# Start-up phase: x staging buffers, weight load order, and Vector engine ordering around the degree count

A Trainium2 kernel in raw Bass, reviewed for correctness before it was run.

## The reference

~~~python
import numpy as np
import jax
import jax.numpy as jnp
def _softmax(x, axis=-1):
    return jax.nn.softmax(x, axis=axis)
def _gelu(x):
    return jax.nn.gelu(x, approximate=True)
def _silu(x):
    return jax.nn.silu(x)
def _sigmoid(x):
    return jax.nn.sigmoid(x)
def _layernorm(x, axis=-1, eps=1e-05):
    m = jnp.mean(x, axis=axis, keepdims=True)
    v = jnp.var(x, axis=axis, keepdims=True)
    return (x - m) / jnp.sqrt(v + eps)
def _scatter_add(tgt, idx, src, axis=0):
    return tgt.at[idx].add(src)
def _segment_sum(src, seg, n):
    return jax.ops.segment_sum(src, seg, n)
kernel_name = 'mk_gnn_resnorm_d2_gnn_r8_6c278c'
def setup_inputs(seed: int=0):
    np.random.seed(seed)
    _w = jnp.asarray
    def _rec_inputs():
        import jax
        import jax.numpy as jnp
        _gk = jax.random.key(seed)
        x = -0.0002117 + 1 * jax.random.normal(jax.random.fold_in(_gk, 1), (6250, 512), jnp.float32)
        _s = jax.random.randint(jax.random.fold_in(_gk, 2), (50000,), 0, 6250, jnp.int32)
        _d = jax.random.randint(jax.random.fold_in(_gk, 3), (50000,), 0, 6250, jnp.int32)
        _loop = jnp.arange(6250, dtype=jnp.int32)
        src = jnp.concatenate([_s, _d, _loop])
        dst = jnp.concatenate([_d, _s, _loop])
        _o = jnp.argsort(dst, stable=True)
        src = src[_o]
        dst = dst[_o]
        return (x, src, dst)
    x, src, dst = _rec_inputs()
    def _L0_gnn_setup():
        import jax, jax.numpy as jnp
        import numpy as np
        N_NODES = 6250
        N_EDGES = 50000
        D = 512
        SELF_LOOP_W = 2.0
        def _gcn_layer(x, W, b, src, dst, n_nodes):
            h = x @ W
            ones = jnp.ones(src.shape[0], dtype=h.dtype)
            deg = jax.ops.segment_sum(ones, dst, num_segments=n_nodes) + SELF_LOOP_W
            dinv = jnp.where(deg > 0, jax.lax.rsqrt(deg), 0.0)
            norm = dinv[src] * dinv[dst]
            msgs = h[src] * norm[:, None]
            agg = jax.ops.segment_sum(msgs, dst, num_segments=n_nodes)
            agg = agg + h * (SELF_LOOP_W * dinv * dinv)[:, None]
            return agg + b
        key = jax.random.key(seed)
        k0, k1, k2, k3 = jax.random.split(key, 4)
        t_rep = jax.random.normal(k0, (N_NODES, D), dtype=jnp.float32)
        edge_index = jax.random.randint(k1, (2, N_EDGES), 0, N_NODES, dtype=jnp.int64)
        W1 = jax.random.normal(k2, (D, D), dtype=jnp.float32) / np.sqrt(D).astype(np.float32)
        b1 = jnp.zeros((D,), jnp.float32)
        W2 = jax.random.normal(k3, (D, D), dtype=jnp.float32) / np.sqrt(D).astype(np.float32)
        b2 = jnp.zeros((D,), jnp.float32)
        return {'t_rep': t_rep, 'edge_index': edge_index, 'W1': W1, 'b1': b1, 'W2': W2, 'b2': b2}
    _L0_gnn_all = _L0_gnn_setup()
    _L0_gnn_in = {k: v for k, v in _L0_gnn_all.items() if k in ('W1', 'b1', 'W2', 'b2')}
    del _L0_gnn_all
    def _L1_gnn_setup():
        import jax, jax.numpy as jnp
        import numpy as np
        N_NODES = 6250
        key = jax.random.key(seed)
        ks = jax.random.split(key, 5)
        d_in, d_out = (512, 512)
        n_edges = 100000
        x = jax.random.normal(ks[0], (N_NODES, d_in), dtype=jnp.float32)
        edge_index = jax.random.randint(ks[1], (2, n_edges), 0, N_NODES, dtype=jnp.int64)
        s = 1.0 / np.sqrt(d_in)
        W_l = jax.random.uniform(ks[2], (d_out, d_in), dtype=jnp.float32, minval=-s, maxval=s)
        b_l = jax.random.uniform(ks[3], (d_out,), dtype=jnp.float32, minval=-s, maxval=s)
        W_r = jax.random.uniform(ks[4], (d_out, d_in), dtype=jnp.float32, minval=-s, maxval=s)
        return {'x': x, 'edge_index': edge_index, 'W_l': W_l, 'b_l': b_l, 'W_r': W_r}
    _L1_gnn_all = _L1_gnn_setup()
    _L1_gnn_in = {k: v for k, v in _L1_gnn_all.items() if k in ('W_l', 'b_l', 'W_r')}
    del _L1_gnn_all
    return {'x': x, 'src': src, 'dst': dst, 'L0_gnn_W1': _L0_gnn_in['W1'], 'L0_gnn_b1': _L0_gnn_in['b1'], 'L0_gnn_W2': _L0_gnn_in['W2'], 'L0_gnn_b2': _L0_gnn_in['b2'], 'L1_gnn_W_l': _L1_gnn_in['W_l'], 'L1_gnn_b_l': _L1_gnn_in['b_l'], 'L1_gnn_W_r': _L1_gnn_in['W_r']}
def reference(x, src, dst, L0_gnn_W1, L0_gnn_b1, L0_gnn_W2, L0_gnn_b2, L1_gnn_W_l, L1_gnn_b_l, L1_gnn_W_r):
    import jax
    import jax.numpy as jnp
    def _L0_gnn_ref(t_rep, edge_index, W1, b1, W2, b2):
        import jax, jax.numpy as jnp
        import numpy as np
        N_NODES = 6250
        N_EDGES = 50000
        D = 512
        SELF_LOOP_W = 2.0
        def _gcn_layer(x, W, b, src, dst, n_nodes):
            h = x @ W
            ones = jnp.ones(src.shape[0], dtype=h.dtype)
            deg = jax.ops.segment_sum(ones, dst, num_segments=n_nodes) + SELF_LOOP_W
            dinv = jnp.where(deg > 0, jax.lax.rsqrt(deg), 0.0)
            norm = dinv[src] * dinv[dst]
            msgs = h[src] * norm[:, None]
            agg = jax.ops.segment_sum(msgs, dst, num_segments=n_nodes)
            agg = agg + h * (SELF_LOOP_W * dinv * dinv)[:, None]
            return agg + b
        src, dst = (edge_index[0], edge_index[1])
        x = _gcn_layer(t_rep, W1, b1, src, dst, N_NODES)
        x = jax.nn.relu(x)
        x = _gcn_layer(x, W2, b2, src, dst, N_NODES)
        x = jax.nn.relu(x)
        return x
    def _L1_gnn_ref(x, edge_index, W_l, b_l, W_r):
        import jax, jax.numpy as jnp
        import numpy as np
        N_NODES = 6250
        x_l = x @ W_l.T + b_l
        src, dst = (edge_index[0], edge_index[1])
        agg = jax.ops.segment_sum(x_l[src], dst, num_segments=N_NODES)
        deg = jax.ops.segment_sum(jnp.ones_like(src, dtype=x.dtype), dst, num_segments=N_NODES)
        out_l = agg / jnp.maximum(deg, 1.0)[:, None]
        out_r = x @ W_r.T
        return out_l + out_r
    edge_index = jnp.stack([src, dst])
    x = _layernorm(x + _L0_gnn_ref(x, edge_index, L0_gnn_W1, L0_gnn_b1, L0_gnn_W2, L0_gnn_b2), axis=-1)
    x = _layernorm(x + _L1_gnn_ref(x, edge_index, L1_gnn_W_l, L1_gnn_b_l, L1_gnn_W_r), axis=-1)
    return x
_drawn_inputs = setup_inputs
def setup_inputs(seed=0):
    import zlib
    import numpy as np
    out = dict(_drawn_inputs(seed))
    spreads = {'L0_gnn_b1': (0.0, 0.1), 'L0_gnn_b2': (0.0, 0.1)}
    factors = {'L1_gnn_b_l': 2.739}
    for name, (base, spread) in spreads.items():
        noise = np.random.default_rng([zlib.crc32(name.encode()), seed]).standard_normal(out[name].shape)
        drawn = base * np.exp(spread * noise) if base else spread * noise
        out[name] = jnp.asarray(drawn.astype(out[name].dtype))
    for name, factor in factors.items():
        out[name] = (out[name] * factor).astype(out[name].dtype)
    return out
~~~

## The kernel before

This version passed the check below.

Parts that the change does not touch are left out, as marked.

~~~python
from contextlib import ExitStack
import concourse.bass as bass
from concourse import mybir
P = 128
D = 512
KD = D // P
CHUNKS = 4
GROUP = CHUNKS * P
SLOTS = 8
BODY = SLOTS * CHUNKS
SPLIT = 4
STAGE = 8
NEXTS = 2
COUNT = 16
LAG = 4
PE_LAG = 2
SUMS = 4
MINE = 4
RES = 4
EPS = 1e-5
SELF_LOOP_W = 2.0
def gnn_program(nc, n_nodes, x, src, dst, dst_groups, w1, b1, w2, b2, wl, bl, wr, out):
# ... lines 23 to 26 left out
    ALU = mybir.AluOpType
    ACT = mybir.ActivationFunctionType
    AX = mybir.AxisListType
    TILES = -(-n_nodes // P)
    ROWS = TILES * P
    GROUPS = dst_groups.shape[0]
    BODIES = GROUPS // SLOTS
    COLS = GROUPS * CHUNKS
    HALVES = -(-GROUPS // P)
    GROWS = GROUPS // HALVES
    LAST = TILES - 1
    assert n_nodes % P and GROUPS > SLOTS
    assert GROWS * HALVES == GROUPS and BODIES * SLOTS == GROUPS and TILES >= 6
    table = [nc.dram_tensor(f"table{n}", (ROWS, D), fp32, kind="Internal").ap() for n in range(3)]
    raw_dram = nc.dram_tensor("raw_ranges", (2, GROUPS), i32, kind="Internal").ap()
    range_dram = nc.dram_tensor("ranges_dram", (1, 2 * GROUPS + 1), i32, kind="Internal").ap()
    ctx = ExitStack()
    with ctx:
        def sb(name, shape, dt):
            return ctx.enter_context(nc.sbuf_tensor(name, shape, dt))
        def pb(name, shape, dt=fp32):
            return ctx.enter_context(nc.psum_tensor(name, shape, dt))
        def sem(name):
            return ctx.enter_context(nc.semaphore(name))
# ... lines 51 to 65 left out
        dst_rel = sb("dst_rel", [P, COLS], fp32)
        src_slot = sb("src_slot", [P, SLOTS, CHUNKS], i32)
        window = sb("window", [P, 2 * P], bf16)
        ident = sb("ident", [P, P], fp32)
        twice = sb("twice", [P, P], fp32)
        zeros = sb("zeros", [P, P], bf16)
        span = sb("span", [P, 1], fp32)
        degree = sb("degree", [P, TILES], fp32)
        dinv = sb("dinv", [P, TILES], fp32)
        rmean = sb("rmean", [P, TILES], fp32)
        share = sb("share", [P, TILES], fp32)
        stats = sb("stats", [P, 6], fp32)
        moment = sb("moment", [P, 2], fp32)
        moments = sb("moments", [P, RES, 2], fp32)
        std = sb("std", [P, RES], fp32)
        rstd = sb("rstd", [P, RES], fp32)
        eps = sb("eps", [P, 1], fp32)
        unit = sb("unit", [P, 1], fp32)
        mean_term = sb("mean_term", [P, RES], fp32)
        ranges = sb("ranges", [1, 2 * GROUPS + 2], i32)
        rows_flat = rows[:, :, :].rearrange("p s f -> p (s f)")
        at = [0]
        def early(width, dt, size=4):
            a = at[0]
            at[0] = a + -(-width * size // 4)
            v = rows_flat[:, a:at[0]]
            return v if dt == fp32 else v.bitcast(dt)
        dst_g = early(HALVES * GROUP, i32).rearrange("p (a e) -> p a e", a=HALVES)
        dst_c = early(COLS, i32)
        dst_bits = early(COLS, i32)
        node_in_tile = early(COLS, fp32)
        tile_of = early(COLS, fp32)
        node_hot = [early(COUNT * P, bf16, 2).rearrange("p (c n) -> p c n", c=COUNT) for _ in range(2)]
        offset = [early(COUNT * TILES, bf16, 2).rearrange("p (c n) -> p c n", c=COUNT) for _ in range(2)]
        tile_hot = [early(COUNT * TILES, bf16, 2).rearrange("p (c n) -> p c n", c=COUNT) for _ in range(2)]
        assert at[0] <= SLOTS * CHUNKS * D
        z_flat = z[:, :, :].rearrange("p a f -> p (a f)")
        raw_i = z_flat[0:1, 0:2 * GROUPS].bitcast(i32)
        raw_f = z_flat[0:1, 2 * GROUPS:4 * GROUPS]
        assert 4 * GROUPS <= RES * D
        group_range = pair[:, 0, 0:2 * HALVES].bitcast(i32).rearrange("p (m a) -> p m a", m=2)
        range_i = pair[:, 1, 0:2 * HALVES].bitcast(i32).rearrange("p (m a) -> p m a", m=2)
        masked_f = agg_sb[0:1, 0:2 * GROUPS + 1] if 2 * GROUPS + 1 <= D else None
        masked_i = aggT[0:1, 0:2 * GROUPS + 1].bitcast(i32)
        steps_f = bias[0:1, 0:GROUPS]
# ... lines 111 to 119 left out
        prod_ps = pb("prod_ps", [P, 2, D])
        count_ps = turn2_ps[:, 0:TILES]
        consts_made = sem("consts_made")
        edges_loaded = sem("edges_loaded")
# ... lines 124 to 130 left out
        lo_loaded = sem("lo_loaded")
        dve_chain = sem("dve_chain")
        passed = sem("passed")
        digits_made = sem("digits_made")
        node_hot_made = sem("node_hot_made")
        offset_made = sem("offset_made")
        squared = sem("squared")
        tile_hot_made = sem("tile_hot_made")
        hots_counted = sem("hots_counted")
        counted = sem("counted")
        degree_made = sem("degree_made")
        root_made = sem("root_made")
        x_loaded = [sem(f"x_loaded{n}") for n in range(8)]
        scaled = sem("scaled")
        rel_made = sem("rel_made")
        weights_loaded = [sem(f"weights_loaded{n}") for n in range(3)]
        own_weights_made = sem("own_weights_made")
        bias_loaded = [sem(f"bias_loaded{n}") for n in range(3)]
        stage_stored = sem("stage_stored")
        table_stored = [sem(f"table_stored{n}") for n in range(4)]
        src_loaded = [sem(f"src_loaded{s}") for s in range(SLOTS)]
        gathered = [sem(f"gathered{s}") for s in range(SLOTS)]
        hi_made = sem("hi_made")
        lo_made = sem("lo_made")
        onehot_made = sem("onehot_made")
        split_free = sem("split_free")
        agg_done = [sem(f"agg_done{n}") for n in range(3)]
        agg_taken = [sem(f"agg_taken{n}") for n in range(3)]
        own_taken = sem("own_taken")
        mine_loaded = [sem(f"mine_loaded{n}") for n in range(3)]
        onehot_next_made = sem("onehot_next_made")
# ... lines 162 to 170 left out
        tiles = []
        scale_of = [dinv, dinv, rmean]
        stored_to = [table[1], table[2], out]
        def passes_of(eng):
            return eng.value_load(ranges[0:1, 2 * GROUPS:2 * GROUPS + 1], min_val=1, max_val=TILES)
        def stand_alone(eng):
            eng.sem_inc(passed, 1)
        def as_tile(eng, value):
            tile = eng.alloc_register(f"tile{len(tiles)}")
            tiles.append(tile)
            eng.reg_mov(tile, value)
            return eng.snap(tile, min_val=0, max_val=LAST)
# ... lines 183 to 187 left out
            return as_tile(eng, t + k)
        def back(eng, t, k):
            if isinstance(t, int):
                return t - k
            tile = eng.alloc_register(f"tile{len(tiles)}")
            tiles.append(tile)
            eng.reg_alu(tile, eng.snap(t - k), 0, ALU.max)
            return eng.snap(tile, min_val=0, max_val=LAST)
        in_rows = rows[:, :, :].rearrange("p s (c f) -> p (s c) f", f=D)
        used = -(-at[0] // D)
        pieces = []
        first = 0
        for size, place, after in ((STAGE, stage, "nothing"), (MINE, mine, "nothing"),
                                   (SLOTS * CHUNKS - used, in_rows[:, used:, :], "nothing"),
                                   (used, in_rows, "degrees"), (STAGE, stage, "stage")):
            last = min(first + size, TILES)
            for a in range(first, last, 9):
                b = min(a + 9, last)
                pieces.append((a, b, place[:, a - first:b - first, :], after))
            first = last
        assert len(pieces) <= 8 and last == TILES
        def compare(eng, to, width, digit, at_chunk, op):
            return eng.tensor_tensor(
                to[:, :, :],
                window[:, 0:width].rearrange("p (o n) -> p o n", o=1).to_broadcast([P, COUNT, width]),
                digit[:, bass.ds(at_chunk, COUNT)].rearrange("p (c o) -> p c o", o=1).to_broadcast([P, COUNT, width]),
                op)
        def load_piece(eng, n):
            a, b, place, _ = pieces[n]
            eng.dma_start(place, x[a * P:b * P, :].rearrange("(t p) f -> p t f", p=P)).then_inc(x_loaded[n], 16)
        block = ctx.enter_context(nc.Block())
        @block.sync
        def _(sp):
            sp.dma_start(dst_g[0:GROWS], dst_groups.rearrange("(a p) e -> p a e", p=GROWS)).then_inc(group_rows_loaded, 16)
            sp.dma_start(dst_c, dst).then_inc(edges_loaded, 16)
            for s in range(SLOTS):
                sp.dma_start(src_slot[:, s, :], src[:, s * CHUNKS:(s + 1) * CHUNKS]).then_inc(src_loaded[s], 16)
            sp.wait_ge(raw_made, 1)
            sp.dma_start(raw_dram.rearrange("m (a p) -> p m a", p=GROWS), range_i[0:GROWS],
                         allow_slow_non_contiguous=True).then_inc(raw_stored, 16)
            sp.wait_ge(raw_stored, 16)
            sp.dma_start(raw_i, raw_dram.rearrange("m (o g) -> o (m g)", o=1)).then_inc(raw_loaded, 16)
            sp.wait_ge(masked_made, 1)
            sp.dma_start(range_dram, masked_i).then_inc(masked_stored, 16)
            sp.wait_ge(masked_stored, 16)
            sp.dma_start(ranges[0:1, 0:2 * GROUPS + 1], range_dram).then_inc(ranges_loaded, 16)
            sp.dma_start(lo_raw[:, 0:GROUPS], range_dram[0:1, 0:GROUPS].to_broadcast([P, GROUPS]))\
              .then_inc(lo_loaded, 16)
            sp.dma_start(lo_raw[:, GROUPS:GROUPS + 1], range_dram[0:1, 2 * GROUPS:2 * GROUPS + 1].to_broadcast([P, 1]))\
              .then_inc(lo_loaded, 16)
            for n, (_, _, _, after) in enumerate(pieces):
                if after == "nothing":
                    load_piece(sp, n)
            sp.dma_start(weight_a[:, :, :], w1.rearrange("(k p) n -> p k n", p=P)).then_inc(weights_loaded[0], 16)
            sp.dma_start(weight_b[:, :, :], w2.rearrange("(k p) n -> p k n", p=P)).then_inc(weights_loaded[1], 16)
            sp.wait_ge(counted, 1)
            sp.wait_ge(rel_made, 1)
            sp.dma_start(bias[0:1, :], b1).then_inc(bias_loaded[0], 16)
            for n, (_, _, _, after) in enumerate(pieces):
                if after == "degrees":
                    load_piece(sp, n)
            for n, (_, _, _, after) in enumerate(pieces):
                if after == "stage":
                    sp.wait_ge(stage_stored, 16)
                    load_piece(sp, n)
            sp.wait_ge(ranges_loaded, 16)
            passes = passes_of(sp)
            for layer in range(3):
                if layer == 1:
                    sp.wait_ge(prod_done[0], TILES)
                    sp.dma_start(bias[0:1, :], b2).then_inc(bias_loaded[1], 16)
                    sp.dma_start(weight_a[:, :, :], wl.rearrange("(k p) n -> p k n", p=P))\
                      .then_inc(weights_loaded[2], 16)
                if layer == 2:
                    sp.wait_ge(prod_done[1], TILES)
                    sp.dma_start(bias[:, :], bl.to_broadcast([P, D])).then_inc(bias_loaded[2], 16)
                    sp.dma_start(weight_b[:, :, :], wr.rearrange("(k p) n -> p k n", p=P))\
                      .then_inc(weights_loaded[2], 16)
                base = sp.snap(passes * (layer * BODIES))
                with sp.Fori(0, passes) as r:
                    with sp.Fori(0, BODIES) as i:
                        n = sp.snap(base + r * BODIES + i + 1)
                        for s in range(SLOTS):
                            sp.wait_ge(gathered[s], n * (16 * CHUNKS))
                            sp.dma_start(src_slot[:, s, :], src[:, bass.ds(i * BODY + BODY + s * CHUNKS, CHUNKS)])\
                              .then_inc(src_loaded[s], 16)
            for s in range(SLOTS):
# ... lines 275 to 277 left out
        def _(pool):
            pool.iota(window[:, :], pattern=[[1, 2 * P]], base=0, channel_multiplier=0,
                      allow_small_or_imprecise_dtypes=True).then_inc(consts_made, 1)
            pool.memset(zeros[:, :], 0.0).then_inc(consts_made, 1)
            pool.memset(eps[:, :], EPS).then_inc(consts_made, 1)
            pool.memset(unit[:, :], 1.0).then_inc(consts_made, 1)
            pool.memset(ones[:, :], 1.0).then_inc(consts_made, 1)
            pool.memset(ident[:, :], 0.0).then_inc(consts_made, 1)
            pool.memset(twice[:, :], 0.0).then_inc(consts_made, 1)
            pool.wait_ge(consts_made, 7)
            for m, v in ((ident, 1.0), (twice, SELF_LOOP_W)):
                pool.affine_select(out=m[:, :], in_=m[:, :], compare_op=ALU.not_equal, fill=v, base=0,
                                   pattern=[[-1, P]], channel_multiplier=1).then_inc(consts_made, 1)
            pool.wait_ge(digits_made, 1)
            with pool.Fori(0, COLS // (2 * COUNT)) as i:
                for s in range(2):
                    pool.wait_ge(hots_counted, i * 2 + (s + 1))
                    stand_alone(pool)
                    compare(pool, offset[s], TILES, tile_of, (i * 2 + s) * COUNT, ALU.subtract).then_inc(offset_made, 1)
            pool.wait_ge(ranges_loaded, 16)
            passes = passes_of(pool)
            for layer in range(3):
                if layer == 0:
                    pool.wait_ge(stage_stored, 16)
                pool.wait_ge(table_stored[layer], 16 * (len(pieces) - 1 if layer == 0 else TILES + RES))
                base = pool.snap(passes * (layer * BODIES))
                with pool.Fori(0, passes) as r:
                    with pool.Fori(0, BODIES) as i:
                        n = pool.snap(base + r * BODIES + i)
                        for s in range(SLOTS):
                            pool.wait_ge(src_loaded[s], n * 16 + 16)
                            pool.wait_ge(lo_made, n * SLOTS + (s + 1))
                            stand_alone(pool)
                            for c in range(CHUNKS):
                                pool.indirect_dma_start(
                                    rows[:, s, c * D:(c + 1) * D], None, table[layer],
                                    bass.IndirectOffsetOnAxis(ap=src_slot[:, s, c:c + 1], axis=0))\
                                    .then_inc(gathered[s], 16)
        @block.scalar
        def _(act):
            act.wait_ge(consts_made, 9)
            with act.Fori(0, COLS // (2 * COUNT)) as i:
                for s in range(2):
                    act.wait_ge(offset_made, i * 2 + (s + 1))
                    act.activation(offset[s], offset[s], ACT.Square).then_inc(squared, 1)
                    act.wait_ge(squared, i * 2 + (s + 1))
                    act.activation(tile_hot[s], offset[s], ACT.Relu, bias=unit[:, 0:1], scale=-1.0)\
                       .then_inc(tile_hot_made, 1)
            act.wait_ge(degree_made, 1)
            act.activation(degree[:, :], degree[:, :], ACT.Sqrt).then_inc(root_made, 1)
            for n, (a, b, place, _) in enumerate(pieces):
                act.wait_ge(scaled, n + 1)
                act.dma_start(table[0][a * P:b * P, :].rearrange("(t p) f -> p t f", p=P), place)\
                   .then_inc(stage_stored if n == 0 else table_stored[0], 16)
            act.wait_ge(ranges_loaded, 16)
            passes = passes_of(act)
            seen = act.alloc_register("act_seen")
            for layer in range(3):
                normed = layer > 0
                def take_sums(t):
                    act.wait_ge(turned[layer], t + 1)
                    if layer == 2:
                        act.wait_ge(mine_loaded[layer], t * 16 + 16)
                        act.activation(pair[:, 0, :], mine[:, bass.ds(t % MINE, 1), :], ACT.Copy).then_inc(own_taken, 1)
                    act.wait_ge(agg_done[layer], t + 1)
                    act.activation(agg_sb[:, :], agg_ps[:, bass.ds(t % SUMS, 1), :], ACT.Identity,
# ... lines 344 to 349 left out
                def relu_first(k):
                    act.wait_ge(prod_done[layer], k + 1)
                    act.wait_ge(table_stored[layer + 1], k * 16 + 16)
                    act.activation(z[:, bass.ds(k % RES, 1), :], prod_ps[:, bass.ds(k % 2, 1), :], ACT.Relu,
                                   scale=dinv[:, bass.ds(k, 1)]).then_inc(prod_free[layer], 1)
                def take_root(k):
                    act.wait_ge(stats_made[layer], k + 1)
                    slot = bass.ds(k % RES, 1)
                    act.activation(std[:, slot], moments[:, slot, 1:2], ACT.Sqrt,
                                   bias=eps[:, 0:1]).then_inc(std_made[layer], 1)
                def normalise(k):
                    act.wait_ge(factors_made[layer], k + 1)
                    zk = z[:, bass.ds(k % RES, 1), :]
                    act.activation(zk, zk, ACT.Identity, bias=mean_term[:, bass.ds(k % RES, 1)],
                                   scale=rstd[:, bass.ds(k % RES, 1)]).then_inc(own_made[layer], 1)
                def load_x(k):
                    act.wait_ge(prod_free[layer], k + 1)
                    act.dma_start(pair[:, bass.ds(k % 2, 1), :], x[bass.ds(k * P, P), :]).then_inc(pair_loaded, 16)
                def load_mine(k):
                    act.wait_ge(mine_loaded[layer], k * 16)
                    if layer == 2:
                        act.wait_ge(own_taken, k + 1)
                    act.dma_start(mine[:, bass.ds(k % MINE, 1), :], table[layer][bass.ds(k * P, P), :])\
                       .then_inc(mine_loaded[layer], 16)
                def store(k):
                    if normed:
                        act.wait_ge(own_made[layer], k + 1)
                    else:
                        act.wait_ge(prod_free[layer], k + 3)
                    act.wait_ge(table_stored[layer + 1], k * 16 + 16 * RES)
                    act.dma_start(stored_to[layer][bass.ds(k * P, P), :], z[:, bass.ds(k % RES, 1), :])\
                       .then_inc(table_stored[layer + 1], 16)
                def step(t):
                    with act.If(t > 0):
# ... lines 384 to 399 left out
                    if normed:
# ... lines 401 to 403 left out
                        with act.If(t > 3):
                            normalise(back(act, t, 4))
                        act.nop()
                    else:
                        with act.If(t > 2):
                            store(back(act, t, 3))
                        act.nop()
                        with act.If(t > 1):
                            relu_first(back(act, t, 2))
                        act.nop()
                if layer == 1:
                    act.dma_start(pair[:, 0, :], x[0:P, :]).then_inc(pair_loaded, 16)
                if layer == 0:
                    act.wait_ge(stage_stored, 16)
                act.wait_ge(table_stored[layer], 16 * (len(pieces) - 1 if layer == 0 else TILES + RES))
                act.dma_start(mine[:, 0, :], table[layer][0:P, :]).then_inc(mine_loaded[layer], 16)
                act.wait_ge(mine_loaded[layer], 16)
                act.dma_start(mine[:, 1, :], table[layer][P:2 * P, :]).then_inc(mine_loaded[layer], 16)
                act.reg_mov(seen, 0)
                base = act.snap(passes * (layer * BODIES * SLOTS))
                before = [act.alloc_register(f"act_before{layer}_{s}") for s in range(LAG)]
                for s in range(LAG):
                    act.reg_mov(before[s], 0)
                with act.Fori(0, passes) as r:
                    with act.Fori(0, BODIES) as i:
                        n = act.snap(base + (r * BODIES + i) * SLOTS)
                        m = act.snap((passes * (layer * BODIES) + r * BODIES + i + 1) * (16 * CHUNKS))
                        for s in range(SLOTS):
                            act.wait_ge(split_free, n + (s + 1))
                            act.wait_ge(gathered[s], m)
                            act.activation(part_hi[:, s % SPLIT, :], rows[:, s, :], ACT.Copy).then_inc(hi_made, 1)
                            done = act.snap(before[s % LAG], min_val=0, max_val=LAST)
                            first = act.snap(seen, min_val=0, max_val=LAST)
                            with act.If(done > first):
                                with act.Fori(first, done) as t:
                                    step(as_tile(act, t))
                                act.reg_mov(seen, done)
                            act.reg_mov(before[s % LAG], hi_of(act, i * SLOTS + s, r))
                first = act.snap(seen, min_val=0, max_val=LAST)
                with act.If(first < LAST):
                    with act.Fori(first, LAST) as t:
                        step(as_tile(act, t))
                act.nop()
# ... lines 447 to 456 left out
                if normed:
# ... lines 458 to 466 left out
                    store(t)
                else:
                    store(t - 3)
                    relu_first(t - 2)
# ... lines 471 to 474 left out
                    store(t)
            act.wait_ge(table_stored[3], 16 * (TILES + RES))
        @block.vector
        def _(dve):
# ... lines 479 to 483 left out
            dve.wait_ge(group_rows_loaded, 16)
            link(dve.tensor_reduce(group_range[0:GROWS, 0, :], dst_g[0:GROWS], AX.X, ALU.min))
            link(dve.tensor_reduce(group_range[0:GROWS, 1, :], dst_g[0:GROWS], AX.X, ALU.max))
            dve.tensor_scalar(range_i[0:GROWS], group_range[0:GROWS], 7, None, ALU.arith_shift_right)\
               .then_inc(raw_made, 1)
            dve.wait_ge(edges_loaded, 16)
            link(dve.tensor_scalar(dst_bits, dst_c, P - 1, None, ALU.bitwise_and))
            link(dve.tensor_copy(node_in_tile, dst_bits))
            link(dve.tensor_scalar(dst_bits, dst_c, 7, None, ALU.arith_shift_right))
            dve.tensor_copy(tile_of, dst_bits).then_inc(digits_made, 1)
            dve.tensor_copy(dst_rel[:, :], dst_c).then_inc(digits_made, 1)
            dve.wait_ge(consts_made, 9)
            dve.wait_ge(digits_made, 2)
            with dve.Fori(0, COLS // (2 * COUNT)) as i:
                for s in range(2):
                    dve.wait_ge(hots_counted, i * 2 + (s + 1))
                    compare(dve, node_hot[s], P, node_in_tile, (i * 2 + s) * COUNT, ALU.is_equal).then_inc(node_hot_made, 1)
            dve.wait_ge(raw_loaded, 16)
            link(dve.tensor_copy(raw_f, raw_i))
            lo_f, hi_f = raw_f[:, 0:GROUPS], raw_f[:, GROUPS:2 * GROUPS]
            link(dve.tensor_tensor(steps_f, hi_f, lo_f, ALU.subtract))
            link(dve.tensor_reduce(worst, steps_f, AX.X, ALU.max))
            link(dve.tensor_tensor(steps_g[:, 0:GROUPS - 1], hi_f[:, 0:GROUPS - 1], lo_f[:, 1:GROUPS], ALU.subtract))
            link(dve.tensor_reduce(worst2, steps_g[:, 0:GROUPS - 1], AX.X, ALU.max))
            link(dve.tensor_scalar(worst, worst, 1.0, None, ALU.subtract))
            link(dve.tensor_tensor(worst, worst, worst2, ALU.max))
            link(dve.tensor_reduce(worst2, steps_g[:, 0:GROUPS - 1], AX.X, ALU.min))
            link(dve.tensor_scalar(worst2, worst2, -1.0, -1.0, ALU.mult, ALU.add))
            link(dve.tensor_tensor(worst, worst, worst2, ALU.max))
            reach = LAG + 1
            link(dve.tensor_tensor(steps_f[:, 0:GROUPS - reach], hi_f[:, reach:GROUPS], hi_f[:, 0:GROUPS - reach],
                                   ALU.subtract))
            link(dve.tensor_reduce(worst2, steps_f[:, 0:GROUPS - reach], AX.X, ALU.max))
            link(dve.tensor_tensor(worst2, worst2, hi_f[:, reach - 1:reach], ALU.max))
            link(dve.tensor_scalar(worst2, worst2, 3.0, None, ALU.subtract))
            link(dve.tensor_tensor(worst, worst, worst2, ALU.max))
            link(dve.tensor_tensor(worst, worst, lo_f[:, 0:1], ALU.max))
            link(dve.tensor_scalar(keep, worst, 1.0, None, ALU.is_lt))
            link(dve.tensor_scalar(masked_f[:, 0:2 * GROUPS], raw_f, keep, None, ALU.mult))
            link(dve.tensor_scalar(masked_f[:, 2 * GROUPS:2 * GROUPS + 1], keep, -float(TILES - 1), float(TILES),
                                   ALU.mult, ALU.add))
            dve.tensor_copy(masked_i, masked_f).then_inc(masked_made, 1)
            dve.wait_ge(counted, 1)
            link(dve.tensor_copy(rmean[:, :], count_ps))
            dve.tensor_scalar(degree[:, :], rmean[:, :], SELF_LOOP_W, None, ALU.add).then_inc(degree_made, 1)
            link(dve.tensor_scalar(dinv[:, :], rmean[:, :], 1.0, None, ALU.max))
            link(dve.tensor_copy(share[:, :], rmean[:, :]))
            link(dve.reciprocal(rmean[:, :], dinv[:, :]))
            link(dve.tensor_tensor(share[:, :], share[:, :], rmean[:, :], ALU.mult))
            dve.wait_ge(root_made, 1)
            link(dve.reciprocal(dinv[:, :], degree[:, :]))
            dve.wait_ge(lo_loaded, 32)
            link(dve.tensor_copy(lo_all, lo_raw))
            link(dve.tensor_scalar(lo_all, lo_all, float(P), None, ALU.mult))
            rel = dst_rel[:, :].rearrange("p (g c) -> p g c", c=CHUNKS)
            link(dve.tensor_tensor(rel, rel, lo_all[:, 0:GROUPS].rearrange("p (g o) -> p g o", o=1)
                                   .to_broadcast([P, GROUPS, CHUNKS]), ALU.subtract))
            dve.sem_inc(rel_made, 1)
            dve.tensor_copy(span[:, :], lo_all[:, GROUPS:GROUPS + 1])
            for n, (a, b, place, _) in enumerate(pieces):
                dve.wait_ge(x_loaded[n], 16)
                for t in range(a, b):
                    last = dve.tensor_scalar(place[:, t - a, :], place[:, t - a, :], dinv[:, t:t + 1], None, ALU.mult)
                last.then_inc(scaled, 1)
            dve.wait_ge(ranges_loaded, 16)
            passes = passes_of(dve)
            seen = dve.alloc_register("dve_seen")
            links = dve.alloc_register("dve_links")
            linked = sem("linked")
            dve.reg_mov(links, 0)
            next_used = [dve.alloc_register(f"dve_next_used{q}") for q in range(NEXTS)]
            for q in range(NEXTS):
                dve.reg_mov(next_used[q], SPLIT)
            for layer in range(3):
# ... lines 558 to 567 left out
                def take_stats(k, f=None):
                    dve.wait_ge(prod_done[layer], k + 1)
                    dve.wait_ge(table_stored[layer + 1], k * 16 + 16)
                    slot = bass.ds(k % RES, 1)
                    zk = z[:, slot, :]
                    pk = prod_ps[:, bass.ds(k % 2, 1), :]
                    if layer == 1:
                        dve.wait_ge(pair_loaded, k * 16 + 16)
                        ins = dve.scalar_tensor_tensor(out=zk, in0=pk, scalar=0.0, in1=pair[:, bass.ds(k % 2, 1), :],
                                                       op0=ALU.max, op1=ALU.add)
                    else:
                        ins = dve.scalar_tensor_tensor(out=zk, in0=bias[:, :].rearrange("p (o f) -> p o f", o=1),
                                                       scalar=share[:, bass.ds(k, 1)], in1=pk,
                                                       op0=ALU.mult, op1=ALU.add)
                    ins.then_inc(prod_free[layer], 1)
                    if f is not None:
                        made = make_reciprocal(f)
                    dve.wait_ge(prod_free[layer], k + 3)
                    stand_alone(dve)
                    taken = marked(dve.bn_stats(stats[:, :], zk))
                    if f is not None:
                        make_mean_term(f, made)
                    until(taken)
                    until(marked(dve.bn_aggr(moment[:, :], stats[:, :])))
                    dve.tensor_copy(moments[:, slot, :], moment[:, :]).then_inc(stats_made[layer], 1)
                def make_reciprocal(f):
                    dve.wait_ge(std_made[layer], f + 1)
                    slot = bass.ds(f % RES, 1)
                    return marked(dve.reciprocal(rstd[:, slot], std[:, slot]))
                def make_mean_term(f, made):
                    slot = bass.ds(f % RES, 1)
                    until(made)
                    dve.scalar_tensor_tensor(out=mean_term[:, slot], in0=moments[:, slot, 0:1], scalar=-1.0,
# ... lines 601 to 611 left out
                if layer == 2:
                    dve.wait_ge(weights_loaded[2], 32)
                    for j in range(KD):
                        block_j = weight_b[:, j, j * P:(j + 1) * P]
                        dve.tensor_tensor(block_j, block_j, ident[:, :], ALU.add).then_inc(own_weights_made, 1)
                    dve.wait_ge(bias_loaded[2], 16)
# ... lines 618 to 668 left out
        def _(pe):
# ... lines 670 to 681 left out
            with pe.Fori(0, COLS // (2 * COUNT)) as i:
                for s in range(2):
                    pe.wait_ge(node_hot_made, i * 2 + (s + 1))
                    pe.wait_ge(tile_hot_made, i * 2 + (s + 1))
                    for c in range(COUNT):
                        last = pe.matmul(count_ps, node_hot[s][:, c, :], tile_hot[s][:, c, :], start=False, stop=False)
                    last.then_inc(hots_counted, 1)
            pe.matmul(count_ps, zeros[:, :], zeros[:, 0:TILES], start=False, stop=True).then_inc(counted, 1)
            pe.wait_ge(ranges_loaded, 16)
            passes = passes_of(pe)
# ... lines 692 to 695 left out
            for layer in range(3):
                weight = [weight_a, weight_b, weight_a][layer]
                def multiply(k):
# ... lines 699 to 706 left out
                    if layer == 2:
                        for j in range(KD):
                            last = pe.matmul(to, pair[:, 1, j * P:(j + 1) * P], weight_b[:, j, :], start=False,
                                             stop=(j == KD - 1))
                    last.then_inc(prod_done[layer], 1)
                def turn(k):
                    pe.wait_ge(agg_taken[layer], k + SUMS)
                    if layer == 2:
                        pe.wait_ge(own_taken, k + (1 + MINE))
                        for j in range(KD):
                            pe.transpose(turn2_ps[:, j * P:(j + 1) * P], pair[:, 0, j * P:(j + 1) * P], ident[:, :])
                    for j in range(KD):
                        last = pe.transpose(turn_ps[:, j * P:(j + 1) * P], agg_sb[:, j * P:(j + 1) * P], ident[:, :])
                    last.then_inc(turned[layer], 1)
                def close(t):
                    to = agg_ps[:, bass.ds(t % SUMS, 1), :]
# ... lines 723 to 725 left out
                    else:
                        last = pe.matmul(to, zeros[:, :], wide_zeros, start=False, stop=True)
                    last.then_inc(agg_done[layer], 1)
                def open_next(t):
                    if not isinstance(t, int):
# ... lines 731 to 736 left out
                def step(t):
# ... lines 738 to 740 left out
                    turn(t)
                def add_chunks(t, q, hots, chunks):
                    to = agg_ps[:, bass.ds(t % SUMS, 1), :]
                    for c in chunks:
# ... lines 745 to 748 left out
                if layer < 2:
                    pe.wait_ge(weights_loaded[layer], 16)
                    pe.wait_ge(bias_loaded[layer], 16)
                else:
                    pe.wait_ge(own_weights_made, KD)
                open_next(-1)
                pe.reg_mov(cur, 0)
# ... lines 756 to 760 left out
                with pe.Fori(0, passes) as r:
                    with pe.Fori(0, BODIES) as i:
                        n = pe.snap(base + (r * BODIES + i) * SLOTS)
                        for s in range(SLOTS):
# ... lines 765 to 775 left out
                            with pe.If(hi > lo):
# ... lines 777 to 781 left out
                                last = add_chunks(hi, s % SPLIT, onehot_next[:, s % NEXTS], range(CHUNKS))
                                last.then_inc(split_free, 1)
                            with pe.Else():
                                add_chunks(lo, s % SPLIT, onehot[:, s % SPLIT], range(CHUNKS - 1, CHUNKS)).then_inc(split_free, 1)
                            pe.reg_mov(cur, hi)
                            done = pe.snap(before[s % PE_LAG], min_val=0, max_val=LAST)
# ... lines 788 to 802 left out
def kernel(x, src, dst, L0_gnn_W1, L0_gnn_b1, L0_gnn_W2, L0_gnn_b2, L1_gnn_W_l, L1_gnn_b_l, L1_gnn_W_r):
# ... lines 804 to 830 left out
    args = [nc.dram_tensor(k, v.shape, mybir.dt.from_np(v.dtype), kind="ExternalInput").ap() for k, v in arrays.items()]
    out = nc.dram_tensor("y_rows", (tiles * P, D), mybir.dt.float32, kind="ExternalOutput").ap()
# ... lines 833 to 836 left out
~~~

## The change

The change shortens the time before layer 0 by loading more of x early. The buffers `weight_a`, `weight_b` and `z`, idle at that point, become staging space, so the stage buffer no longer has to be used twice and `stage_stored` goes away. The weights are loaded once every scaled piece has been stored to `table[0]`. On the Vector engine the range computation moves in between the one-hot trips, so that `masked_made` fires early, and the relative destinations are finished before the wait for the square root.

~~~diff
--- before.py
+++ after.py
@@ -139,15 +139,14 @@
         hots_counted = sem("hots_counted")
         counted = sem("counted")
         degree_made = sem("degree_made")
         root_made = sem("root_made")
-        x_loaded = [sem(f"x_loaded{n}") for n in range(8)]
+        x_loaded = [sem(f"x_loaded{n}") for n in range(11)]
         scaled = sem("scaled")
         rel_made = sem("rel_made")
         weights_loaded = [sem(f"weights_loaded{n}") for n in range(3)]
         own_weights_made = sem("own_weights_made")
         bias_loaded = [sem(f"bias_loaded{n}") for n in range(3)]
-        stage_stored = sem("stage_stored")
         table_stored = [sem(f"table_stored{n}") for n in range(4)]
         src_loaded = [sem(f"src_loaded{s}") for s in range(SLOTS)]
         gathered = [sem(f"gathered{s}") for s in range(SLOTS)]
         hi_made = sem("hi_made")
@@ -196,17 +195,17 @@
         in_rows = rows[:, :, :].rearrange("p s (c f) -> p (s c) f", f=D)
         used = -(-at[0] // D)
         pieces = []
         first = 0
-        for size, place, after in ((STAGE, stage, "nothing"), (MINE, mine, "nothing"),
-                                   (SLOTS * CHUNKS - used, in_rows[:, used:, :], "nothing"),
-                                   (used, in_rows, "degrees"), (STAGE, stage, "stage")):
+        for size, place, late in ((STAGE, stage, False), (KD, weight_a, False), (KD, weight_b, False),
+                                  (MINE, mine, False), (RES, z, False),
+                                  (SLOTS * CHUNKS - used, in_rows[:, used:, :], False), (used, in_rows, True)):
             last = min(first + size, TILES)
-            for a in range(first, last, 9):
-                b = min(a + 9, last)
-                pieces.append((a, b, place[:, a - first:b - first, :], after))
+            for a in range(first, last, 8):
+                b = min(a + 8, last)
+                pieces.append((a, b, place[:, a - first:b - first, :], late))
             first = last
-        assert len(pieces) <= 8 and last == TILES
+        assert last == TILES
         def compare(eng, to, width, digit, at_chunk, op):
             return eng.tensor_tensor(
                 to[:, :, :],
                 window[:, 0:width].rearrange("p (o n) -> p o n", o=1).to_broadcast([P, COUNT, width]),
@@ -234,23 +233,20 @@
             sp.dma_start(lo_raw[:, 0:GROUPS], range_dram[0:1, 0:GROUPS].to_broadcast([P, GROUPS]))\
               .then_inc(lo_loaded, 16)
             sp.dma_start(lo_raw[:, GROUPS:GROUPS + 1], range_dram[0:1, 2 * GROUPS:2 * GROUPS + 1].to_broadcast([P, 1]))\
               .then_inc(lo_loaded, 16)
-            for n, (_, _, _, after) in enumerate(pieces):
-                if after == "nothing":
+            for n, (_, _, _, late) in enumerate(pieces):
+                if not late:
                     load_piece(sp, n)
-            sp.dma_start(weight_a[:, :, :], w1.rearrange("(k p) n -> p k n", p=P)).then_inc(weights_loaded[0], 16)
-            sp.dma_start(weight_b[:, :, :], w2.rearrange("(k p) n -> p k n", p=P)).then_inc(weights_loaded[1], 16)
             sp.wait_ge(counted, 1)
             sp.wait_ge(rel_made, 1)
             sp.dma_start(bias[0:1, :], b1).then_inc(bias_loaded[0], 16)
-            for n, (_, _, _, after) in enumerate(pieces):
-                if after == "degrees":
+            for n, (_, _, _, late) in enumerate(pieces):
+                if late:
                     load_piece(sp, n)
-            for n, (_, _, _, after) in enumerate(pieces):
-                if after == "stage":
-                    sp.wait_ge(stage_stored, 16)
-                    load_piece(sp, n)
+            sp.wait_ge(table_stored[0], 16 * len(pieces))
+            sp.dma_start(weight_a[:, :, :], w1.rearrange("(k p) n -> p k n", p=P)).then_inc(weights_loaded[0], 16)
+            sp.dma_start(weight_b[:, :, :], w2.rearrange("(k p) n -> p k n", p=P)).then_inc(weights_loaded[1], 16)
             sp.wait_ge(ranges_loaded, 16)
             passes = passes_of(sp)
             for layer in range(3):
                 if layer == 1:
@@ -296,11 +292,9 @@
                     compare(pool, offset[s], TILES, tile_of, (i * 2 + s) * COUNT, ALU.subtract).then_inc(offset_made, 1)
             pool.wait_ge(ranges_loaded, 16)
             passes = passes_of(pool)
             for layer in range(3):
-                if layer == 0:
-                    pool.wait_ge(stage_stored, 16)
-                pool.wait_ge(table_stored[layer], 16 * (len(pieces) - 1 if layer == 0 else TILES + RES))
+                pool.wait_ge(table_stored[layer], 16 * (len(pieces) if layer == 0 else TILES + RES))
                 base = pool.snap(passes * (layer * BODIES))
                 with pool.Fori(0, passes) as r:
                     with pool.Fori(0, BODIES) as i:
                         n = pool.snap(base + r * BODIES + i)
@@ -327,9 +321,9 @@
             act.activation(degree[:, :], degree[:, :], ACT.Sqrt).then_inc(root_made, 1)
             for n, (a, b, place, _) in enumerate(pieces):
                 act.wait_ge(scaled, n + 1)
                 act.dma_start(table[0][a * P:b * P, :].rearrange("(t p) f -> p t f", p=P), place)\
-                   .then_inc(stage_stored if n == 0 else table_stored[0], 16)
+                   .then_inc(table_stored[0], 16)
             act.wait_ge(ranges_loaded, 16)
             passes = passes_of(act)
             seen = act.alloc_register("act_seen")
             for layer in range(3):
@@ -412,11 +406,9 @@
                             relu_first(back(act, t, 2))
                         act.nop()
                 if layer == 1:
                     act.dma_start(pair[:, 0, :], x[0:P, :]).then_inc(pair_loaded, 16)
-                if layer == 0:
-                    act.wait_ge(stage_stored, 16)
-                act.wait_ge(table_stored[layer], 16 * (len(pieces) - 1 if layer == 0 else TILES + RES))
+                act.wait_ge(table_stored[layer], 16 * (len(pieces) if layer == 0 else TILES + RES))
                 act.dma_start(mine[:, 0, :], table[layer][0:P, :]).then_inc(mine_loaded[layer], 16)
                 act.wait_ge(mine_loaded[layer], 16)
                 act.dma_start(mine[:, 1, :], table[layer][P:2 * P, :]).then_inc(mine_loaded[layer], 16)
                 act.reg_mov(seen, 0)
@@ -493,12 +485,15 @@
             dve.tensor_copy(tile_of, dst_bits).then_inc(digits_made, 1)
             dve.tensor_copy(dst_rel[:, :], dst_c).then_inc(digits_made, 1)
             dve.wait_ge(consts_made, 9)
             dve.wait_ge(digits_made, 2)
-            with dve.Fori(0, COLS // (2 * COUNT)) as i:
-                for s in range(2):
-                    dve.wait_ge(hots_counted, i * 2 + (s + 1))
-                    compare(dve, node_hot[s], P, node_in_tile, (i * 2 + s) * COUNT, ALU.is_equal).then_inc(node_hot_made, 1)
+            def hots(begin, end):
+                with dve.Fori(begin, end) as i:
+                    for s in range(2):
+                        dve.wait_ge(hots_counted, i * 2 + (s + 1))
+                        compare(dve, node_hot[s], P, node_in_tile, (i * 2 + s) * COUNT, ALU.is_equal)\
+                            .then_inc(node_hot_made, 1)
+            hots(0, 2)
             dve.wait_ge(raw_loaded, 16)
             link(dve.tensor_copy(raw_f, raw_i))
             lo_f, hi_f = raw_f[:, 0:GROUPS], raw_f[:, GROUPS:2 * GROUPS]
             link(dve.tensor_tensor(steps_f, hi_f, lo_f, ALU.subtract))
@@ -522,25 +517,26 @@
             link(dve.tensor_scalar(masked_f[:, 0:2 * GROUPS], raw_f, keep, None, ALU.mult))
             link(dve.tensor_scalar(masked_f[:, 2 * GROUPS:2 * GROUPS + 1], keep, -float(TILES - 1), float(TILES),
                                    ALU.mult, ALU.add))
             dve.tensor_copy(masked_i, masked_f).then_inc(masked_made, 1)
+            hots(2, COLS // (2 * COUNT))
             dve.wait_ge(counted, 1)
             link(dve.tensor_copy(rmean[:, :], count_ps))
             dve.tensor_scalar(degree[:, :], rmean[:, :], SELF_LOOP_W, None, ALU.add).then_inc(degree_made, 1)
             link(dve.tensor_scalar(dinv[:, :], rmean[:, :], 1.0, None, ALU.max))
             link(dve.tensor_copy(share[:, :], rmean[:, :]))
             link(dve.reciprocal(rmean[:, :], dinv[:, :]))
             link(dve.tensor_tensor(share[:, :], share[:, :], rmean[:, :], ALU.mult))
-            dve.wait_ge(root_made, 1)
-            link(dve.reciprocal(dinv[:, :], degree[:, :]))
             dve.wait_ge(lo_loaded, 32)
             link(dve.tensor_copy(lo_all, lo_raw))
             link(dve.tensor_scalar(lo_all, lo_all, float(P), None, ALU.mult))
             rel = dst_rel[:, :].rearrange("p (g c) -> p g c", c=CHUNKS)
             link(dve.tensor_tensor(rel, rel, lo_all[:, 0:GROUPS].rearrange("p (g o) -> p g o", o=1)
                                    .to_broadcast([P, GROUPS, CHUNKS]), ALU.subtract))
             dve.sem_inc(rel_made, 1)
             dve.tensor_copy(span[:, :], lo_all[:, GROUPS:GROUPS + 1])
+            dve.wait_ge(root_made, 1)
+            link(dve.reciprocal(dinv[:, :], degree[:, :]))
             for n, (a, b, place, _) in enumerate(pieces):
                 dve.wait_ge(x_loaded[n], 16)
                 for t in range(a, b):
                     last = dve.tensor_scalar(place[:, t - a, :], place[:, t - a, :], dinv[:, t:t + 1], None, ALU.mult)
~~~

## The check

The check is the build for the chip, then a run in the instruction-level simulator with its race detector on. The run must end, and the outputs must be finite and agree with the reference within bounds. The ways it can end:

A. it passes
B. a data race: two accesses to the same memory (SBUF, PSUM or DRAM) that nothing orders, a PSUM bank conflict among them
C. a semaphore race: a wait that different increments can meet, or an increment or clear that is not ordered with a wait and can change what the wait sees
D. deadlock or hang: instructions wait on each other for ever, whether the build finds the cycle, the simulator stops, or the run times out
E. NaN or inf turns up in an output or on the way
F. wrong values: finite, but they differ from the reference by more than the check allows
G. a read of memory that was never written or still holds another tile's data, or an access out of bounds
H. the build refuses the kernel: no space, an operand or instruction that the hardware rules do not allow, or a check of the builder such as low-precision accumulation
I. the chip stops the program with an error

## The review, before the run

**Sizes.** 6250 nodes give TILES = 49. The 106250 edges give 208 groups, so BODIES = 26, COLS = 832 and HALVES = 2. The early buffers take 1024 + 4·832 + 2·1024 + 2·392 + 2·392 = 7968 words, so `used` = 16.

**Pieces.** They are 0–8 stage, 8–12 `weight_a`, 12–16 `weight_b`, 16–20 `mine`, 20–24 `z`, 24–32 and 32–40 in the upper rows, and 40–48 and 48–49 late. That is nine pieces against eleven `x_loaded` semaphores. The last bound is min(56, 49) = 49, so `assert last == TILES` holds. Upper rows begin at word 8192, past 7968, so early loads do not touch the early buffers.

**`z` as staging (most delicate).** Partition 0 of `z` holds `raw_i` and `raw_f` (words 0–831). Their last reader is the `masked_f` product. It is linked and precedes `tensor_copy(masked_i, masked_f).then_inc(masked_made, 1)`. SP waits for `masked_made` and then `masked_stored` before any `load_piece`, so the DMA into `z` is ordered behind every raw access. The next user is `relu_first` in layer 0 on the Scalar engine. That engine first waits for `table_stored[0]` at 16·9, which includes the store out of `z`. The pre-set count on `table_stored[1]` therefore does not let it in early.

**Weights as staging.** The order is x load, `x_loaded`, DVE scale, `scaled`, Scalar store, `table_stored[0]`. SP waits for `16 * len(pieces)` = 144 before loading w1 and w2. PE still waits on `weights_loaded[layer]`. No cycle exists: by then SP has issued every x load and the bias load, and the stores need nothing from SP or layer 0. `ident` is added into `weight_b` and `aggT` is bitcast to i32, so weights and operands are fp32 and the staging dtype matches.

**`table_stored[0]`.** Nine stores add 16 each. Pool, Scalar and SP all wait for exactly 144. Nine DMAs share the semaphore, but only the full total is awaited. The Trainium skill's "DMA: Bandwidth & Descriptors" says intermediate values tell nothing and the full count means landed. Every shown use of `stage_stored` is removed.

**Stage, mine and rows.** Stage is now filled once and its store is in the 144. Gathers into rows and loads into `mine` sit behind that same wait. Late pieces still wait for `counted` and `rel_made`.

**One-hot loop split.** `hots(0, 2)` covers indices 0–3 and `hots(2, 26)` covers 4–51. `i` starts at 2, so the waits `i * 2 + (s + 1)` continue at 5 and there are 52 increments, as PE expects. Between them DVE waits for `raw_loaded`, which needs only `raw_made`, issued earlier, and SP. PE, Pool and Scalar pause until DVE returns; nothing they hold is needed for `raw_loaded`. The shown range scratch lies in `z`, `pair`, `bias`, `agg_sb` and `aggT`, not in `node_in_tile` or the hot buffers.

**DVE reordering.** `reciprocal(dinv, degree)` now follows the `rel` work but still follows `root_made`. It is linked before the scaling reads `dinv` as a pointer scalar. The skill's "VectorE: DVE Perf Modes" says DRAIN alone does not protect such a read; the link supplies the wait. The temporary use of `dinv` for `rmean` is linked before it. `lo_loaded` at 32 is still the full total of its two DMAs.

**Values.** Each tile is scaled once by its own `dinv[:, t:t+1]` and stored to its own rows. The arithmetic is unchanged.

**Least trust.** The definitions of `steps_g`, `lo_raw` and `lo_all` are not shown. If `lo_raw` or `lo_all` lay in `z`, the x load would race with the `lo_all` work after `counted`. If `steps_g` or `lo_raw` overlaid `node_in_tile`, the split loop would read damage. The assert on `z` accounts only for `4 * GROUPS`, and `steps_f` lives in `bias`, which argues against both. The old version limits the other overlays: the stage, mine, weight and upper-row areas were already filled before the `lo_all` work.

Chances: A 0.80, B 0.09, C 0.01, D 0.03, E 0.01, F 0.03, G 0.01, H 0.02, I 0.00.

Forecast: A

## The result

The version passed the check.

## Which parts matter

Each of these was run through the same check:

- the change without its part at lines 200 to 242 (from `for size, place, after in ((STAGE, stage, "nothing"), (MINE, mine, "no`) of the kernel before: failed with a data race ("RaceCondition: Single-core race (core 0) / WRITE(stage) without proper synchronization with prior op WRITE(stage) that updates x_loaded0 to 16, but this WRITE only waited on x_loaded0 >= 0. Both are SDMA packets (numbered per (queue, engine) ring, over the whole run, in the order their producers registered them): prior is packets on HWDGE queue of SP (qSPDynamicHW) engines 0,1,2,3,4,5,6,7,8,9,10,11,12,13,14,15 (#16 on engine 0); current is packets on HWDGE queue of SP (qSPDynamicHW) engines 0,1,2,3,4,5,6,7,8,9,10,11,12,13,14,15 (#23 on engine 0): same ri")

## Why

The version passed. The counts below assume 208 groups, worked out from 106250 edges, since the host code that builds `dst_groups` is left out.

**`z` as staging.** This place was newly exposed. `raw_i` and `raw_f` occupy words 0–831 of partition 0 of `z`, and x tiles 20–23 now land there. The last shown reader of `raw_f` is the `masked_f` product, linked ahead of `dve.tensor_copy(masked_i, masked_f).then_inc(masked_made, 1)`. SP passes `sp.wait_ge(masked_made, 1)` and `sp.wait_ge(masked_stored, 16)` before its first `load_piece`. Issuing the x loads above those waits would have put a DMA write into live scratch (not run).

**Leaving `z`.** `relu_first` writes `z` in layer 0. The Scalar engine first waits for `table_stored[0]` at 16·9 = 144, which includes the store out of `z`. A total of `len(pieces) - 1`, kept from the old lines, would have been met with 16 increments still missing, from one store or spread over several (not run).

**Weights as staging.** SP waits for `16 * len(pieces)` before it loads w1 and w2, so both buffers have been stored by then. The shown code closes no cycle through this wait. Every x load and the first bias load precede it in SP's stream, and the loop of nine stores waits on `scaled` alone. Leaving the two weight loads where they stood would have let them overwrite staged x (not run: the failing run below has the early weight loads, but its old table stages no x in the weight buffers).

**Stage filled once.** `stage_stored` existed because the old table filled stage a second time. The new table has one stage entry, 0–8, and ends at min(56, 49) = 49, so SP's wait on it has nothing left to guard. The Pool and Scalar waits on it, which covered the store of tiles 0–7 to `table[0]`, are now part of the 144.

The run without lines 200 to 242 bears on the piece table and the SP loops. It brings back the string labels, the early `nothing` loop and the early weight loads. The later loop keeps `if late: load_piece(sp, n)`. Every label is a non-empty string, so that loop takes every piece and loads piece 0 into stage again.

The packet numbers in the message agree, if each DMA is one packet on engine 0. Sixteen SP DMAs precede the pieces, so piece 0 is #16. The four `nothing` pieces are #16–#19, the weights #20 and #21, the bias #22, and the second load of piece 0 is #23. Those are the two packets the message names. Nothing between them waits on `x_loaded0`, as it says.

**Split one-hot loop.** `hots(0, 2)` and `hots(2, COLS // (2 * COUNT))` together give 4 + 48 = 52 increments, and `i` continues at 2, so the `hots_counted` thresholds continue. PE still finds one `node_hot_made` per step. Starting the second call at 0 would have produced extra increments and repeated chunks (not run). The range work between the calls waits on `raw_loaded`, which depends on `raw_made`, earlier in DVE order, and on SP.

**Moved reciprocal.** It still follows `dve.wait_ge(root_made, 1)`, and `link` stands between it and the scaling that reads `dinv`.

**Not settled.** The failing run mixes old labels with a new loop, so it shows that the table and its loops belong together. It does not test the `z` order, the weight order or the count of 144 one by one. Where `lo_raw`, `lo_all` and `steps_g` lie is left out. That they do not collide with the newly staged `z` or the later one-hot steps rests on the pass itself.

## On a chip

The pass does not show that start-up became shorter, which only a measurement on the chip would tell. Nine stores share `table_stored[0]`; the shown code waits only for their full total of 144, and the Trainium skill's page "DMA: Bandwidth & Descriptors" says the full count is what shows that all data landed. No chip run is shown.

## The review in hindsight

The forecast was right. The deciding step was the one on `z`: the review found the raw range scratch there, followed its last reader to `masked_made`, and noted that SP waits for it "before any `load_piece`". The full count of 144 then closed the weight buffers, `mine`, stage and rows together.

Its line "Stage is now filled once and its store is in the 144" names the condition that the run without the piece-table part violates.

Two inferences were weak, though harmless. The assert on `z` and the place of `steps_f` say little about where `steps_g`, `lo_raw` and `lo_all` lie. The i32 bitcast of `aggT` shows only a four-byte element, so it is thin support for the dtype of `weight_a`.

## What to carry to other kernels

When a buffer gains a staging role, find the last reader of its old contents and the first writer after the staging, and name the wait that orders each against the staging DMAs. When a reuse guard is dropped, count that the buffer is now filled only once, and find what else waited on the guard. A table and the loops that test its fields must change together: here a run with the old labels under the new truth test loaded a buffer twice and raced. Where several DMAs in flight share a semaphore, do not read an intermediate count as one of them done; wait for their full total, recomputed from the new number of DMAs.
